# Regrouping of the intra-chunk score matmuls: four head pairs of one token tile per step, with matching changes to the score semaphore, the masking wait and the value matmuls' indexing

A Trainium2 kernel in raw Bass, reviewed for correctness before it was run.

## The reference

~~~python
import numpy as np
import jax
import jax.numpy as jnp
def _softmax(x, axis=-1):
    return jax.nn.softmax(x, axis=axis)
def _gelu(x):
    return jax.nn.gelu(x, approximate=True)
def _silu(x):
    return jax.nn.silu(x)
def _sigmoid(x):
    return jax.nn.sigmoid(x)
def _layernorm(x, axis=-1, eps=1e-05):
    m = jnp.mean(x, axis=axis, keepdims=True)
    v = jnp.var(x, axis=axis, keepdims=True)
    return (x - m) / jnp.sqrt(v + eps)
def _scatter_add(tgt, idx, src, axis=0):
    return tgt.at[idx].add(src)
def _segment_sum(src, seg, n):
    return jax.ops.segment_sum(src, seg, n)
kernel_name = 'mk_prb_d1_jaxref_r8_6e9a6e'
def setup_inputs(seed: int=0):
    np.random.seed(seed)
    _w = jnp.asarray
    def _L0_attn_setup():
        import jax, jax.numpy as jnp
        import numpy as np
        H = 16
        CHUNK = 64
        EPS = 1e-05
        def _forward(x, wq, wk, wv, wo, fq1_w, fq1_b, fq2_w, fq2_b, fk1_w, fk1_b, fk2_w, fk2_b, norm_w):
            B, L, D = x.shape
            dk = D // H
            def proj(w):
                return (x @ w.T).reshape(B, L, H, dk).transpose(0, 2, 1, 3)
            q, k, v = (proj(wq), proj(wk), proj(wv))
            q = (q @ fq1_w.T + fq1_b) * (q @ fq2_w.T + fq2_b)
            k = (k @ fk1_w.T + fk1_b) * (k @ fk2_w.T + fk2_b)
            scale = dk ** (-0.5)
            n = L // CHUNK
            qc = q.reshape(B, H, n, CHUNK, dk) * scale
            kc = k.reshape(B, H, n, CHUNK, dk)
            vc = v.reshape(B, H, n, CHUNK, dk)
            kv = jnp.einsum('bhncd,bhnce->bhnde', kc, vc)
            kv = jnp.cumsum(kv, axis=2)
            kv = jnp.concatenate([jnp.zeros_like(kv[:, :, :1]), kv[:, :, :-1]], axis=2)
            inter = jnp.einsum('bhncd,bhnde->bhnce', qc, kv)
            s = jnp.einsum('bhncd,bhnmd->bhncm', qc, kc)
            mask = jnp.tril(jnp.ones((CHUNK, CHUNK), bool))
            s = jnp.where(mask, s, 0.0)
            intra = jnp.einsum('bhncm,bhnmd->bhncd', s, vc)
            o = (inter + intra).reshape(B, H, L, dk)
            o = o * jax.lax.rsqrt(jnp.mean(o * o, axis=-1, keepdims=True) + EPS) * norm_w
            o = o.transpose(0, 2, 1, 3).reshape(B, L, D)
            return o @ wo.T
        key = jax.random.key(seed)
        ks = jax.random.split(key, 16)
        B, L, D = (2, 512, 256)
        dk = D // H
        g = 2 ** (-2.5)
        def xav(k, n):
            lim = g * np.sqrt(6.0 / (2 * n))
            return jax.random.uniform(k, (n, n), jnp.float32, -lim, lim)
        return {'x': jax.random.normal(ks[0], (B, L, D), jnp.float32), 'wq': xav(ks[1], D), 'wk': xav(ks[2], D), 'wv': xav(ks[3], D), 'wo': xav(ks[4], D), 'fq1_w': xav(ks[5], dk), 'fq1_b': jnp.zeros((dk,), jnp.float32), 'fq2_w': xav(ks[6], dk), 'fq2_b': jnp.zeros((dk,), jnp.float32), 'fk1_w': xav(ks[7], dk), 'fk1_b': jnp.zeros((dk,), jnp.float32), 'fk2_w': xav(ks[8], dk), 'fk2_b': jnp.zeros((dk,), jnp.float32), 'norm_w': jnp.ones((dk,), jnp.float32)}
    _L0_attn_in = _L0_attn_setup()
    def _L0_ffn_setup():
        import jax, jax.numpy as jnp
        import numpy as np
        TOP_P = 0.9
        S, B, H, I, E = (256, 4, 256, 512, 8)
        def _top_p_weights(probs, top_p):
            order = jnp.argsort(-probs, axis=-1)
            sp = jnp.take_along_axis(probs, order, axis=-1)
            cum = jnp.cumsum(sp, axis=-1)
            exceed = cum > top_p
            first_idx = jnp.argmax(exceed, axis=-1)
            first = jnp.arange(probs.shape[-1])[None, :] == first_idx[:, None]
            keep = ~exceed | first
            kept = jnp.where(keep, sp, 0.0)
            t_idx = jnp.arange(probs.shape[0])[:, None]
            return jnp.zeros_like(probs).at[t_idx, order].set(kept)
        key = jax.random.key(seed)
        ks = jax.random.split(key, 5)
        scale = 0.02
        return {'hidden_states': jax.random.normal(ks[0], (S, B, H), dtype=jnp.float32), 'router_w': jax.random.normal(ks[1], (E, H), dtype=jnp.float32) * scale, 'gate_w': jax.random.normal(ks[2], (E, I, H), dtype=jnp.float32) * scale, 'up_w': jax.random.normal(ks[3], (E, I, H), dtype=jnp.float32) * scale, 'down_w': jax.random.normal(ks[4], (E, H, I), dtype=jnp.float32) * scale}
    _L0_ffn_in = _L0_ffn_setup()
    _d = {'L0_attn_x': _L0_attn_in['x'], 'L0_attn_wq': _L0_attn_in['wq'], 'L0_attn_wk': _L0_attn_in['wk'], 'L0_attn_wv': _L0_attn_in['wv'], 'L0_attn_wo': _L0_attn_in['wo'], 'L0_attn_fq1_w': _L0_attn_in['fq1_w'], 'L0_attn_fq1_b': _L0_attn_in['fq1_b'], 'L0_attn_fq2_w': _L0_attn_in['fq2_w'], 'L0_attn_fq2_b': _L0_attn_in['fq2_b'], 'L0_attn_fk1_w': _L0_attn_in['fk1_w'], 'L0_attn_fk1_b': _L0_attn_in['fk1_b'], 'L0_attn_fk2_w': _L0_attn_in['fk2_w'], 'L0_attn_fk2_b': _L0_attn_in['fk2_b'], 'L0_attn_norm_w': _L0_attn_in['norm_w'], 'L0_ffn_router_w': _L0_ffn_in['router_w'], 'L0_ffn_gate_w': _L0_ffn_in['gate_w'], 'L0_ffn_up_w': _L0_ffn_in['up_w'], 'L0_ffn_down_w': _L0_ffn_in['down_w']}
    _x0 = _d['L0_attn_x']
    _d['L0_attn_x'] = jax.random.normal(jax.random.fold_in(jax.random.key(seed), 1), (16, 256, 256), dtype=_x0.dtype)
    del _x0
    return _d
def reference(L0_attn_x, L0_attn_wq, L0_attn_wk, L0_attn_wv, L0_attn_wo, L0_attn_fq1_w, L0_attn_fq1_b, L0_attn_fq2_w, L0_attn_fq2_b, L0_attn_fk1_w, L0_attn_fk1_b, L0_attn_fk2_w, L0_attn_fk2_b, L0_attn_norm_w, L0_ffn_router_w, L0_ffn_gate_w, L0_ffn_up_w, L0_ffn_down_w):
    def _L0_attn_ref(x, wq, wk, wv, wo, fq1_w, fq1_b, fq2_w, fq2_b, fk1_w, fk1_b, fk2_w, fk2_b, norm_w):
        import jax, jax.numpy as jnp
        import numpy as np
        H = 16
        CHUNK = 64
        EPS = 1e-05
        def _forward(x, wq, wk, wv, wo, fq1_w, fq1_b, fq2_w, fq2_b, fk1_w, fk1_b, fk2_w, fk2_b, norm_w):
            B, L, D = x.shape
            dk = D // H
            def proj(w):
                return (x @ w.T).reshape(B, L, H, dk).transpose(0, 2, 1, 3)
            q, k, v = (proj(wq), proj(wk), proj(wv))
            q = (q @ fq1_w.T + fq1_b) * (q @ fq2_w.T + fq2_b)
            k = (k @ fk1_w.T + fk1_b) * (k @ fk2_w.T + fk2_b)
            scale = dk ** (-0.5)
            n = L // CHUNK
            qc = q.reshape(B, H, n, CHUNK, dk) * scale
            kc = k.reshape(B, H, n, CHUNK, dk)
            vc = v.reshape(B, H, n, CHUNK, dk)
            kv = jnp.einsum('bhncd,bhnce->bhnde', kc, vc)
            kv = jnp.cumsum(kv, axis=2)
            kv = jnp.concatenate([jnp.zeros_like(kv[:, :, :1]), kv[:, :, :-1]], axis=2)
            inter = jnp.einsum('bhncd,bhnde->bhnce', qc, kv)
            s = jnp.einsum('bhncd,bhnmd->bhncm', qc, kc)
            mask = jnp.tril(jnp.ones((CHUNK, CHUNK), bool))
            s = jnp.where(mask, s, 0.0)
            intra = jnp.einsum('bhncm,bhnmd->bhncd', s, vc)
            o = (inter + intra).reshape(B, H, L, dk)
            o = o * jax.lax.rsqrt(jnp.mean(o * o, axis=-1, keepdims=True) + EPS) * norm_w
            o = o.transpose(0, 2, 1, 3).reshape(B, L, D)
            return o @ wo.T
        return _forward(x, wq, wk, wv, wo, fq1_w, fq1_b, fq2_w, fq2_b, fk1_w, fk1_b, fk2_w, fk2_b, norm_w)
    def _L0_ffn_ref(hidden_states, router_w, gate_w, up_w, down_w):
        import jax, jax.numpy as jnp
        import numpy as np
        TOP_P = 0.9
        S, B, H, I, E = (256, 4, 256, 512, 8)
        def _top_p_weights(probs, top_p):
            order = jnp.argsort(-probs, axis=-1)
            sp = jnp.take_along_axis(probs, order, axis=-1)
            cum = jnp.cumsum(sp, axis=-1)
            exceed = cum > top_p
            first_idx = jnp.argmax(exceed, axis=-1)
            first = jnp.arange(probs.shape[-1])[None, :] == first_idx[:, None]
            keep = ~exceed | first
            kept = jnp.where(keep, sp, 0.0)
            t_idx = jnp.arange(probs.shape[0])[:, None]
            return jnp.zeros_like(probs).at[t_idx, order].set(kept)
        s, b, h = hidden_states.shape
        x = hidden_states.reshape(-1, h)
        probs = jax.nn.softmax(x @ router_w.T, axis=-1)
        w = _top_p_weights(probs, TOP_P)
        out = jnp.zeros_like(x)
        n_exp = router_w.shape[0]
        for e in range(n_exp):
            g = jax.nn.silu(x @ gate_w[e].T)
            u = x @ up_w[e].T
            y = g * u @ down_w[e].T
            out = out + y * w[:, e:e + 1]
        return out.reshape(s, b, h)
    x = L0_attn_x
    xn = _layernorm(x, axis=-1)
    x = x + _L0_attn_ref(xn, L0_attn_wq, L0_attn_wk, L0_attn_wv, L0_attn_wo, L0_attn_fq1_w, L0_attn_fq1_b, L0_attn_fq2_w, L0_attn_fq2_b, L0_attn_fk1_w, L0_attn_fk1_b, L0_attn_fk2_w, L0_attn_fk2_b, L0_attn_norm_w) + _L0_ffn_ref(xn, L0_ffn_router_w, L0_ffn_gate_w, L0_ffn_up_w, L0_ffn_down_w)
    return x
_drawn_inputs = setup_inputs
def setup_inputs(seed=0):
    import zlib
    import numpy as np
    out = dict(_drawn_inputs(seed))
    spreads = {'L0_attn_fq1_b': (0.0, 0.8),
     'L0_attn_fq2_b': (0.0, 0.78),
     'L0_attn_fk1_b': (0.0, 0.698),
     'L0_attn_fk2_b': (0.0, 0.8),
     'L0_attn_norm_w': (1.0, 0.6)}
    factors = {'L0_attn_wq': 8.0,
     'L0_attn_wk': 7.375,
     'L0_attn_wv': 5.176,
     'L0_attn_wo': 5.184,
     'L0_attn_fq1_w': 7.765,
     'L0_attn_fq2_w': 8.0,
     'L0_attn_fk1_w': 8.0,
     'L0_attn_fk2_w': 7.218,
     'L0_ffn_router_w': 8.0,
     'L0_ffn_gate_w': 6.546,
     'L0_ffn_up_w': 6.46,
     'L0_ffn_down_w': 6.469}
    for name, (base, spread) in spreads.items():
        noise = np.random.default_rng([zlib.crc32(name.encode()), seed]).standard_normal(out[name].shape)
        drawn = base * np.exp(spread * noise) if base else spread * noise
        out[name] = jnp.asarray(drawn.astype(out[name].dtype))
    for name, factor in factors.items():
        out[name] = (out[name] * factor).astype(out[name].dtype)
    return out
~~~

## The kernel before

This version passed the check below.

Parts that the change does not touch are left out, as marked.

~~~python
from contextlib import ExitStack
import concourse.bass as bass
from concourse import mybir
from concourse.alu_op_type import AluOpType as ALU
F32 = mybir.dt.float32
F32R = mybir.dt.float32r
BF16 = mybir.dt.bfloat16
I32 = mybir.dt.int32
U32 = mybir.dt.uint32
ACT = mybir.ActivationFunctionType
X_AXIS = mybir.AxisListType.X
P = 128
NT = 4096
D = 256
KC = D // P
BLK = 512
NBLK = NT // BLK
TT = BLK // P
DK = 16
HH = P // DK
PAIRS = HH // 2
NE = 8
NI = 512
IC = NI // P
TOP_P = 0.9
LN_EPS = 1e-5
RMS_EPS = 1e-5
AUG = D + NE
FT = 256
SUB = FT // P
MAX_TILES = NT // FT
MIN_TILES = 2
WE = KC * NI * 2 + IC * D
PIECES = 8
PW = WE // PIECES
NPAIR = 2 * PAIRS
NS = 8
LAG = 2
DMA = 16
def pair(p):
    g = p % 2 * 2
    return p // 4, p // 2 % 2, (g, g + 1)
class Chain:
    def __init__(self, eng, sem, base=None):
        self.eng, self.sem, self.base, self.n = eng, sem, base, 0
    def link(self, ins):
        ins.then_inc(self.sem, 1)
        self.n += 1
        self.eng.wait_ge(self.sem, self.n if self.base is None else self.base + self.n)
class TileCounts:
    def __init__(self, eng, n_tiles):
        self.eng, self.n_tiles = eng, n_tiles
        self.present = eng.alloc_register("tiles_of_expert")
        self.following = eng.alloc_register("tiles_of_next")
        self.load_next(0)
        self.step()
    def load_next(self, e):
        n = self.eng.value_load(self.n_tiles[0:1, bass.ds(e, 1)], min_val=MIN_TILES, max_val=MAX_TILES)
        self.eng.reg_mov(self.following, n)
    def now(self):
        return self.eng.snap(self.present, min_val=MIN_TILES, max_val=MAX_TILES)
    def step(self):
        self.eng.reg_mov(self.present, self.following)
def build(nc, x, wqk_nat, small, wvr, wo, wffn, out):
    ctx = ExitStack()
    with ctx:
        def sb(name, shape, dt=F32):
            return ctx.enter_context(nc.sbuf_tensor(name, shape, dt))
        def ps(name, shape, dt=F32):
            return ctx.enter_context(nc.psum_tensor(name, shape, dt))
        def sem(name):
            return ctx.enter_context(nc.semaphore(name))
        x_blk = x.rearrange("(s t p) d -> s p t d", t=TT, p=P)
        out_blk = out.rearrange("(s t p) d -> s p t d", t=TT, p=P)
        table = nc.dram_tensor("gather_table", [NT, AUG], F32, kind="Internal").ap()
        table_blk = table.rearrange("(s t p) d -> s p t d", t=TT, p=P)
        ident = sb("ident", [P, P])
        head_mask = sb("head_mask", [P, HH, DK])
        head_mean = sb("head_mean", [P, P])
        causal = sb("causal", [P, P])
        before = sb("before", [P, P], BF16)
        ones_bf = sb("ones_bf", [P, P], BF16)
        lo_iota = sb("lo_iota", [P, P], BF16)
        hi_iota = sb("hi_iota", [P, NT // P], BF16)
        part = sb("part", [P, 1])
        lower_e = sb("lower_e", [P, NE, NE])
        parity = sb("parity", [P, 2])
        eps = sb("eps", [P, 1])
        bq2 = sb("bq2", [P, 1])
        smalls = sb("smalls", [P, 4 * DK + 5])
        wqk_hi = sb("wqk_hi", [P, 4, KC, D], F32R)
        wqk_lo = sb("wqk_lo", [P, 4, KC, D], F32R)
        wvr_hi = sb("wvr_hi", [P, KC, AUG], F32R)
        wvr_lo = sb("wvr_lo", [P, KC, AUG], F32R)
        wo_hi = sb("wo_hi", [P, KC, D], F32R)
        wo_lo = sb("wo_lo", [P, KC, D], F32R)
        feat = sb("feat", [P, 4, P])
# ... lines 98 to 110 left out
        def sb1(name, shape, dt=F32):
            return ph1.enter_context(nc.sbuf_tensor(name, shape, dt))
# ... lines 113 to 130 left out
        k = sb1("k", [P, 2, BLK])
        qz = sb1("qz", [P, 2, 2, BLK])
        k_tok = sb1("k_tok", [P, 2, 2, P])
        kv = sb1("kv", [P, 2, 2, P])
        vz = sb1("vz", [P, TT, 2 * PAIRS, 4, DK])
        s_sb = sb1("s_sb", [P, NS, 4, P])
        sq = sb1("sq", [P, 2, BLK])
        rstd_o = sb1("rstd_o", [P, 2, BLK])
# ... lines 139 to 162 left out
        def sb2(name, shape, dt=F32):
            return ph2.enter_context(nc.sbuf_tensor(name, shape, dt))
# ... lines 165 to 178 left out
        A = [ps(f"A{i}", [P, 512]) for i in range(4)]
        S_both = ps("S", [P, 2, 512])
        S = [S_both[:, i, :] for i in range(2)]
# ... lines 182 to 189 left out
        O = [ps(f"O{i}", [P, 512]) for i in range(2)]
        names = ("small_in vo_in natural masks counts feat_ok fused_ps fused_ok split_ok setup_dve setup_act "
                 "x_in xn_ok xt_ps xhi_ok xlo_ok lg_ok proj_ps t2_ok qk_ok qz_ok xstat_ok v_ps v_ok kt_ps kt_ok kv_ps kv_ok "
                 "s_ps s_ok pv_ps sq_ok ms_ps ro_ok var_ok rs0_ok ln_x_ok ln_o_ok on_ok onhi_ok onlo_ok wo_ps xr_in yout_free y_ok "
                 "ls_ok ex_ok sel_ok rank_ps rank_ok slot_ok lo_ok oh_ok idx_ps idx_ok w_ok table_in wtab_in "
                 "dve_step pool_step tab_ok w_in wsplit "
# ... lines 196 to 198 left out
        (small_in, vo_in, natural, masks, counts, feat_ok, fused_ps, fused_ok, split_ok, setup_dve, setup_act,
         x_in, xn_ok, xt_ps, xhi_ok, xlo_ok, lg_ok, proj_ps, t2_ok, qk_ok, qz_ok, xstat_ok, v_ps, v_ok, kt_ps, kt_ok, kv_ps, kv_ok,
         s_ps, s_ok, pv_ps, sq_ok, ms_ps, ro_ok, var_ok, rs0_ok, ln_x_ok, ln_o_ok, on_ok, onhi_ok, onlo_ok, wo_ps, xr_in, yout_free, y_ok,
         ls_ok, ex_ok, sel_ok, rank_ps, rank_ok, slot_ok, lo_ok, oh_ok, idx_ps, idx_ok, w_ok, table_in, wtab_in,
         dve_step, pool_step, tab_ok, w_in, wsplit,
# ... lines 204 to 209 left out
        def bank_gu(ic):
            return (A[1], A[2], A[3], S[0])[ic]
        block = ctx.enter_context(nc.Block())
        @block.sync
        def _(sp):
# ... lines 215 to 240 left out
            def next_weights(e):
                sp.wait_ge(wsplit, PIECES * e)
                sp.dma_start(w_raw[:, :], wffn[min(e, NE - 1)]).then_inc(w_in, DMA)
            first_half(0, True, True)
            with sp.Fori(0, NBLK - 3) as s:
                first_half(s + 1, False, True)
            first_half(NBLK - 2, False, False)
            first_half(NBLK - 1, False, False, True)
            sp.wait_ge(y_ok, 2 * NBLK)
            sp.dma_start(xr[:, :, :], x_blk[NBLK - 1]).then_inc(xr_in, DMA)
# ... lines 251 to 255 left out
        def _(pool):
# ... lines 257 to 280 left out
            g.memset(eps[:, :], RMS_EPS)
            g.iota(lo_iota[:, :], pattern=[[1, P]], base=0, channel_multiplier=0, allow_small_or_imprecise_dtypes=True)
            g.iota(hi_iota[:, :], pattern=[[P, NT // P]], base=0, channel_multiplier=0,
                   allow_small_or_imprecise_dtypes=True)
            g.iota(part[:, :], pattern=[[0, 1]], base=0, channel_multiplier=1, allow_small_or_imprecise_dtypes=True)
            g.iota(from_end[:, :], pattern=[[-P, TT]], base=NT - 1, channel_multiplier=-1,
                   allow_small_or_imprecise_dtypes=True)
            g.iota(tile_no[:, :], pattern=[[1, TT]], base=0, channel_multiplier=0,
                   allow_small_or_imprecise_dtypes=True)
            g.memset(base[:, :, :], 0.0)
            g.memset(idx_acc[:, :, :, :], 0.0)
            g.memset(vz[:, :, :, :, :], 0.0).then_inc(counts, 1)
            g.memset(yout[:, 0, 0:1], 0.0).then_inc(yout_free, DMA)
            def outputs_low(s, half):
                pool.wait_ge(onhi_ok, 2 * s + half + 1)
                g.tensor_tensor(on_lo[:, half, :], on[:, half, :], on_hi[:, half, :].bitcast(F32),
                                ALU.subtract).then_inc(onlo_ok, 1)
            def low_piece(par, c0):
                whi = w_hi[par][:, bass.ds(c0, PW)]
                g.tensor_tensor(w_lo[par][:, bass.ds(c0, PW)], w_raw[:, bass.ds(c0, PW)], whi.bitcast(F32),
                                ALU.subtract).then_inc(wsplit, 1)
            def add_rows():
                for sub, landed in enumerate((scattered_a, scattered_b)):
                    pool.indirect_dma_start(
                        out=out, out_offset=bass.IndirectOffsetOnAxis(ap=s_idx[:, sub:sub + 1], axis=0),
# ... lines 306 to 352 left out
            def scatter():
# ... lines 354 to 359 left out
                link(g.tensor_copy(s_idx[:, :], idx_all[:, bass.ds(pool.snap(col2, min_val=0, max_val=NE * (NT // P) - SUB), SUB)]))
                for sub, (scaled, landed) in enumerate(((ya_ok, scattered_a), (yd_ok, scattered_b))):
                    pool.wait_ge(scaled, n)
                    pool.sem_inc(pool_gate, 1)
# ... lines 364 to 394 left out
        def _(act):
# ... lines 396 to 414 left out
            def one_hot_tokens(s):
                act.wait_ge(slot_ok, s + 1)
                a.activation(oh_rhs[:, :, 0, :], oh_hi[:, :, :], ACT.Copy, scale=part[:, 0:1])
                for t in range(TT):
                    e = slice(t * NE, (t + 1) * NE)
                    last = a.activation(oh_rhs[:, e, 1, :], oh_hi[:, e, :], ACT.Copy, scale=tile_no[:, t:t + 1])
                last.then_inc(oh_ok, 1)
# ... lines 422 to 434 left out
            def queries_masked(s, half):
                act.wait_ge(qk_ok, 4 * s + half + 2)
                for par in range(2):
                    last = a.activation(qz[:, half, par, :], q[:, half, :], ACT.Copy, scale=parity[:, par:par + 1])
                last.then_inc(qz_ok, 1)
            def queries2(s, half):
                act.wait_ge(proj_ps, 4 * s + half + 2)
                a.activation(t2q[:, half, :], q_banks[half][1][:, :], ACT.Identity, bias=bq2[:, 0:1],
                             scale=DK ** -0.5).then_inc(t2_ok, 1)
            def high_piece(par, c0):
                a.activation(w_hi[par][:, bass.ds(c0, PW)], w_raw[:, bass.ds(c0, PW)], ACT.Copy).then_inc(whi_ok, 1)
            def values_out(s, t):
                act.wait_ge(v_ps, TT * s + (1, 3, 2, 4)[t])
# ... lines 448 to 492 left out
            token_rstd(0)
            norm_apply(0, True)
            for f in range(4):
                if f == 2:
# ... lines 497 to 503 left out
            queries_masked(0, 0)
            first_half(0, True, False)
            with act.Fori(0, NBLK - 2) as s:
                second_half(s, False)
                first_half(s + 1, False, False)
            second_half(NBLK - 2, False)
            first_half(NBLK - 1, False, True)
            second_half(NBLK - 1, True)
            act.wait_ge(w_in, DMA)
            for piece in range(PIECES // 2):
# ... lines 514 to 555 left out
                if split:
                    high_piece(1 - e_par, 6 * PW)
                    high_piece(1 - e_par, 7 * PW)
                act.reg_mov(wcol, t * (SUB * NE) + e)
                act.reg_add(done, done, 1)
            tokens_hi(0)
            token_weights(0)
            tiles = TileCounts(act, n_tiles)
            with act.Fori(0, NE // 2) as ep:
                for e_par in range(2):
                    n = tiles.now()
                    tiles.load_next(ep * 2 + (e_par + 1))
                    tile(ep * 2 + e_par, True)
                    with act.Fori(1, n):
                        tile(ep * 2 + e_par)
                    tiles.step()
            outputs_a(act.snap(done, min_val=0, max_val=NE * MAX_TILES))
        @block.vector
        def _(dve):
            v = nc.vector
            chain_reg = dve.alloc_register("dve_base")
            dve.reg_mov(chain_reg, 0)
            def norm_stats(s, chain):
                dve.wait_ge(x_in, DMA * s + DMA)
                for t in range(TT):
                    last = v.bn_stats(stats[:, t, :], xa[:, t, :])
                chain.link(last)
                dve.sem_inc(dve_gate, 1)
                for t in range(TT):
                    last = v.bn_aggr(mv[:, t, :], stats[:, t, :])
                chain.link(last)
                v.tensor_scalar(var_eps[:, :], mv[:, :, 1], LN_EPS, None, ALU.add).then_inc(var_ok, 1)
            def norm_refine(s, chain):
                dve.wait_ge(rs0_ok, s + 1)
                chain.link(v.tensor_tensor(newton[:, :], rstd_x[:, :], rstd_x[:, :], ALU.mult))
                chain.link(v.tensor_tensor(newton[:, :], newton[:, :], var_eps[:, :], ALU.mult))
                chain.link(v.tensor_scalar(newton[:, :], newton[:, :], -0.5, 1.5, ALU.mult, ALU.add))
                chain.link(v.tensor_tensor(rstd_x[:, :], rstd_x[:, :], newton[:, :], ALU.mult))
                v.scalar_tensor_tensor(nmr_x[:, :], mv[:, :, 0], -1.0, rstd_x[:, :], ALU.mult, ALU.mult).then_inc(xstat_ok, 1)
            def tokens_low(s, c, banks=xt_banks):
                dve.wait_ge(xhi_ok, KC * s + c + 1)
                v.tensor_tensor(xT_lo[:, c, :], banks[c][:, :], xT_hi[:, c, :].bitcast(F32), ALU.subtract).then_inc(xlo_ok, 1)
            def logits_out(s, half):
                dve.wait_ge(v_ok, TT * s + 2 * half + 2)
                v.tensor_copy(lg[:, half, :], values_banks[half][:, D:AUG])
                v.tensor_copy(lg[:, half + 2, :], values_banks[half + 2][:, D:AUG]).then_inc(lg_ok, 1)
            def queries(s, half):
                dve.wait_ge(t2_ok, 4 * s + half + 2)
                v.scalar_tensor_tensor(q[:, half, :], q_banks[half][0][:, :], smalls[:, 4 * DK:4 * DK + 1], t2q[:, half, :],
                                       ALU.add, ALU.mult).then_inc(qk_ok, 1)
            def keys(s, half):
                dve.wait_ge(t2_ok, 4 * s + (1, 4)[half])
                v.scalar_tensor_tensor(k[:, half, :], k_banks[half][0][:, :], smalls[:, 4 * DK + 2:4 * DK + 3],
                                       t2k[:, half, :], ALU.add, ALU.mult).then_inc(qk_ok, 1)
            def masked_scores(s, p):
                dve.wait_ge(s_ps, 2 * NPAIR * s + 2 * p + 2)
                v.tensor_tensor(s_sb[:, 2 * p % NS:2 * p % NS + 2, :, :].rearrange("p a n c -> p (a n) c"),
                                S_both[:, :, :].rearrange("p a (n c) -> p (a n) c", n=4),
                                causal[:, :].unsqueeze(1).to_broadcast([P, 8, P]), ALU.mult).then_inc(s_ok, 1)
            def softmax_head(s, chain):
                dve.wait_ge(lg_ok, 2 * s + 2)
                chain.link(v.tensor_reduce(mx[:, :], lg[:, :, :], axis=X_AXIS, op=ALU.max))
                v.tensor_tensor(ls[:, :, :], lg[:, :, :], mx[:, :].unsqueeze(2).to_broadcast([P, TT, NE]),
                                ALU.subtract).then_inc(ls_ok, 1)
            def softmax_tail(s, chain):
                dve.wait_ge(ex_ok, s + 1)
                chain.link(v.tensor_reduce(sm[:, :], ex[:, :, :], axis=X_AXIS, op=ALU.add))
                chain.link(v.reciprocal(sm[:, :], sm[:, :]))
                chain.link(v.tensor_tensor(pr[:, :, :], ex[:, :, :], sm[:, :].unsqueeze(2).to_broadcast([P, TT, NE]),
                                           ALU.mult))
            def choose(s, step, chain, first=False):
                pf = pr[:, :, :].unsqueeze(2).to_broadcast([P, TT, NE, NE])
                pe = pr[:, :, :].unsqueeze(3).to_broadcast([P, TT, NE, NE])
                if step == 0:
                    v.tensor_tensor(c_gt[:, :, :, :], pf, pe, ALU.is_gt)
                    chain.link(v.tensor_tensor(c_eq[:, :, :, :], pf, pe, ALU.is_equal))
                if step == 1:
                    chain.link(v.tensor_tensor(c_eq[:, :, :, :], c_eq[:, :, :, :],
                                               lower_e[:, :, :].unsqueeze(1).to_broadcast([P, TT, NE, NE]), ALU.mult))
                    chain.link(v.tensor_tensor(c_gt[:, :, :, :], c_gt[:, :, :, :], c_eq[:, :, :, :], ALU.add))
                if step == 2:
                    chain.link(v.tensor_tensor(c_gt[:, :, :, :], c_gt[:, :, :, :], pf, ALU.mult))
                    chain.link(v.tensor_reduce(cum[:, :, :], c_gt[:, :, :, :], axis=X_AXIS, op=ALU.add))
                    chain.link(v.tensor_scalar(keep[:, :, :], cum[:, :, :], TOP_P, None, ALU.is_le))
                    v.tensor_copy(sel[:, :, :], keep[:, :, :]).then_inc(sel_ok, 1)
                    if not first:
                        dve.wait_ge(wtab_in, DMA * s)
                    v.tensor_tensor(wgt[:, :, :], pr[:, :, :], keep[:, :, :], ALU.mult).then_inc(w_ok, 1)
            def slots(s, step, chain):
                if step == 0:
                    dve.wait_ge(rank_ps, s + 1)
                    for t in range(TT):
                        chain.link(v.tensor_tensor(base[:, t + 1, :], base[:, t, :],
                                                   rank_bank[:, TT * NE + t * NE:TT * NE + (t + 1) * NE], ALU.add))
                    v.tensor_tensor(slot[:, :, :], rank_bank[:, 0:TT * NE].rearrange("p (t e) -> p t e", t=TT),
                                    base[:, 0:TT, :], ALU.add).then_inc(rank_ok, 1)
                    return
                chain.link(v.tensor_scalar(keep[:, :, :], keep[:, :, :], -1.0, 1.0, ALU.mult, ALU.add))
                chain.link(v.tensor_tensor(keep[:, :, :], keep[:, :, :],
                                           from_end[:, :].unsqueeze(2).to_broadcast([P, TT, NE]), ALU.mult))
                dve.wait_ge(rank_ok, s + 1)
                chain.link(v.tensor_tensor(slot[:, :, :], slot[:, :, :], keep[:, :, :], ALU.add))
                chain.link(v.tensor_copy(slot_i[:, :, :], slot[:, :, :]))
                chain.link(v.tensor_scalar(lo_i[:, :, :], slot_i[:, :, :], P - 1, None, ALU.bitwise_and))
                twice = lambda a: a[:, :, :].rearrange("p t e -> p (t e)").unsqueeze(2).to_broadcast([P, TT * NE, 2])
                chain.link(v.tensor_copy(slot_lo[:, :, :], twice(lo_i)))
                chain.link(v.tensor_tensor(slot_hi[:, :, :], twice(slot), slot_lo[:, :, :], ALU.subtract))
                one_hot_rows(oh_hi, hi_iota, slot_hi, slice(0, TT * NE)).then_inc(slot_ok, 1)
                v.tensor_scalar(from_end[:, :], from_end[:, :], float(-BLK), None, ALU.add)
                chain.link(v.tensor_copy(base[:, 0, :], base[:, TT, :]))
            def one_hot_rows(table, numbers, slots2, rows):
                n, m = rows.stop - rows.start, numbers.shape[1] // 2
                return v.tensor_tensor(
                    table[:, rows, :].rearrange("p n (m two) -> p n m two", two=2),
                    numbers[:, :].rearrange("p (m two) -> p m two", two=2).unsqueeze(1).to_broadcast([P, n, m, 2]),
                    slots2[:, rows, :].unsqueeze(2).to_broadcast([P, n, m, 2]), ALU.is_equal)
            def one_hot(s, part):
                n = TT * NE // 2
                ins = one_hot_rows(oh_lo, lo_iota, slot_lo, slice(part * n, part * n + n))
                if part == 1:
                    ins.then_inc(lo_ok, 1)
# ... lines 677 to 701 left out
            def first_low_piece(piece):
                dve.wait_ge(whi_ok, piece + 1)
                cols = slice(piece * PW, (piece + 1) * PW)
                v.tensor_tensor(w_lo[0][:, cols], w_raw[:, cols], w_hi[0][:, cols].bitcast(F32),
                                ALU.subtract).then_inc(wsplit, 1)
# ... lines 707 to 764 left out
            norm_refine(0, chain)
            for par in range(2):
                last = v.tensor_reduce(parity[:, par:par + 1], head_mask[:, par:HH:2, 0:1].rearrange("p h d -> p d h"),
                                       axis=X_AXIS, op=ALU.add)
            v.tensor_scalar(bq2[:, :], smalls[:, 4 * DK + 1:4 * DK + 2], DK ** -0.5, None,
# ... lines 770 to 790 left out
            queries(0, 0)
            first_half(0, True, False, chain)
            dve.reg_mov(chain_reg, chain.n)
            with dve.Fori(0, NBLK - 2) as s:
# ... lines 795 to 799 left out
            second_half(NBLK - 2, False, chain)
            first_half(NBLK - 1, False, True, chain)
            second_half(NBLK - 1, True, chain)
            chain.link(v.tensor_scalar(cum[0:1, 0, :], base[0:1, 0, :], float(FT - 1), None, ALU.add))
            chain.link(v.tensor_copy(cnt_i[:, :], cum[0:1, 0, :]))
# ... lines 805 to 832 left out
            def outputs_b(t):
# ... lines 834 to 837 left out
                v.tensor_scalar(ybuf[:, 1, :], O[1][:, 0:D], w_tok[:, bass.ds(c + NE, 1)], None, ALU.mult).then_inc(yd_ok, 1)
            def low_piece(par, piece, n):
                dve.wait_ge(whi_ok, n + (piece + 1))
                cols = slice(piece * PW, (piece + 1) * PW)
                v.tensor_tensor(w_lo[par][:, cols], w_raw[:, cols], w_hi[par][:, cols].bitcast(F32),
                                ALU.subtract).then_inc(wsplit, 1)
            def tile(e, split=False):
                t = dve.snap(done, min_val=0, max_val=NE * MAX_TILES - 1)
                outputs_b(t)
                if split:
                    low_piece(1 - e_par, 0, (e + 1) * PIECES)
                    low_piece(1 - e_par, 1, (e + 1) * PIECES)
                for ic in range(IC):
                    dve.wait_ge(silu_ok, t * IC + (ic + 1))
                    v.tensor_tensor(h[:, ic, :], sg[:, ic, :], bank_gu(ic)[:, FT:2 * FT], ALU.mult).then_inc(h_free, 1)
                    if split:
                        low_piece(1 - e_par, 2 + ic, (e + 1) * PIECES)
                    if ic == IC - 1:
                        tokens_lo(t + 1)
                    dve.wait_ge(hhi_ok, t * IC + (ic + 1))
                    v.tensor_tensor(h_lo[:, ic, :], h[:, ic, :], h_hi[:, ic, :].bitcast(F32),
                                    ALU.subtract).then_inc(hlo_ok, 1)
                if split:
                    low_piece(1 - e_par, 6, (e + 1) * PIECES)
                    low_piece(1 - e_par, 7, (e + 1) * PIECES)
                dve.reg_mov(wcol, t * (SUB * NE) + e)
                dve.reg_add(done, done, 1)
            tokens_lo(0)
            tiles = TileCounts(dve, n_tiles)
            with dve.Fori(0, NE // 2) as ep:
                for e_par in range(2):
                    n = tiles.now()
                    tiles.load_next(ep * 2 + (e_par + 1))
                    tile(ep * 2 + e_par, True)
                    with dve.Fori(1, n):
                        tile(ep * 2 + e_par)
                    tiles.step()
            outputs_b(dve.snap(done, min_val=0, max_val=NE * MAX_TILES))
        @block.tensor
        def _(pe):
            mm = nc.tensor.matmul
            def product(out_ap, l_hi, l_lo, r_hi, r_lo, n, k):
                mm(out_ap, l_hi, r_hi, start=(k == 0), stop=False)
                mm(out_ap, l_hi, r_lo, start=False, stop=False)
                return mm(out_ap, l_lo, r_hi, start=False, stop=(k == n - 1))
            def transposes(s, c, banks=xt_banks):
                pe.wait_ge(xn_ok, s + 1)
                for t in range(TT):
                    last = nc.tensor.transpose(banks[c][:, t * P:(t + 1) * P], xna[:, t, c * P:(c + 1) * P], ident[:, :])
                last.then_inc(xt_ps, 1)
            def project(bank, f, half):
                w = slice(half * P, (half + 1) * P)
                for c in range(KC):
                    last = product(bank[:, :], wqk_hi[:, f, c, w], wqk_lo[:, f, c, w], xT_hi[:, c, :], xT_lo[:, c, :], KC, c)
                return last
            def values_logits(s, t):
                tok = slice(t * P, (t + 1) * P)
                for c in range(KC):
                    o = product(values_banks[t][:, 0:AUG], xT_hi[:, c, tok], xT_lo[:, c, tok],
                                wvr_hi[:, c, :], wvr_lo[:, c, :], KC, c)
                o.then_inc(v_ps, 1)
            def scores(s, p, first=False):
                half, chunk, gs = pair(p)
                if p == 4:
                    pe.wait_ge(qk_ok, 4 * s + 4)
                if p == 0 or p == 4:
                    pe.wait_ge(qz_ok, 2 * s + half + 1)
                if p or not first:
                    pe.wait_ge(s_ok, NPAIR * s + p)
                for n in range(2):
                    t = n * 2 + chunk
                    tok = slice(t * P, (t + 1) * P)
                    for b, g in enumerate(gs):
                        rows = slice(32 * g, 32 * g + 32)
                        last = mm(S[b][:, n * 2 * P:(n + 1) * 2 * P], k[rows, half, tok], qz[rows, half, :, tok],
                                  start=True, stop=True, tile_position=(32 * g, 0))
                        if n == 1:
                            last.then_inc(s_ps, 1)
            def values(s, quad, first=False):
                half, chunk = quad // 2, quad % 2
                if quad == 0 and not first:
                    pe.wait_ge(on_ok, 2 * s - 1)
                if quad == 0:
                    pe.wait_ge(v_ok, TT * s + 2)
                if quad == 1:
                    pe.wait_ge(v_ok, TT * s + TT)
                if chunk == 1:
                    pe.wait_ge(kv_ok, 2 * s + half + 1)
                    for b in range(2):
                        second = slice((2 * b + 1) * P, (2 * b + 2) * P)
                        mm(O[half][:, second], kv[:, half, b, :], q[:, half, second], start=False, stop=True,
                           skip_group_check=True)
                pe.wait_ge(s_ok, NPAIR * s + 2 * (quad + 1))
                for n in range(4):
                    t, par = n // 2 * 2 + chunk, n % 2
                    for g in range(PAIRS):
                        w = vz[:, t, half * PAIRS + g, 2 * par:2 * par + 2, :].rearrange("p a d -> p (a d)")
                        last = mm(O[half][32 * g:32 * g + 32, t * P:(t + 1) * P], w, s_sb[:, (PAIRS * quad + g) % NS, n, :],
                                  start=(chunk == 0 and n == 0), stop=True, skip_group_check=True, tile_position=(0, 32 * g))
                last.then_inc(pv_ps, 1)
            def mean_squares(s, half):
                pe.wait_ge(sq_ok, 2 * s + half + 1)
                mm(ms_bank[:, :], head_mean[:, :], sq[:, half, :], start=True, stop=True).then_inc(ms_ps, 1)
            def slot_tokens(s):
                pe.wait_ge(oh_ok, s + 1)
                pe.wait_ge(lo_ok, s + 1)
                for e in range(NE):
                    for t in range(TT):
                        n = t * NE + e
                        o = mm(idx_bank[:, e * 64:(e + 1) * 64], oh_lo[:, n, :],
                               oh_rhs[:, n, :, :].rearrange("p a n -> p (a n)"), start=(t == 0), stop=(t == TT - 1))
                o.then_inc(idx_ps, 1)
            def output_projection(s, i):
                pe.wait_ge(onlo_ok, 2 * s + 2)
                for t in (2 * i, 2 * i + 1):
                    tok = slice(t * P, (t + 1) * P)
                    for half in range(2):
                        o = product(wo_banks[i][:, t % 2 * D:(t % 2 + 1) * D], on_hi[:, half, tok], on_lo[:, half, tok],
                                    wo_hi[:, half, :], wo_lo[:, half, :], 2, half)
                o.then_inc(wo_ps, 1)
            def keys_by_token(s, half):
                pe.wait_ge(qk_ok, 4 * s + (1, 4)[half])
                for b in range(2):
                    tok = slice(2 * b * P, (2 * b + 1) * P)
                    o = nc.tensor.transpose(kt_banks[half][:, b * P:(b + 1) * P], k[:, half, tok], ident[:, :])
                o.then_inc(kt_ps, 1)
            def state(s, half):
                pe.wait_ge(kt_ok, 2 * s + half + 1)
                for b in range(2):
                    rhs = vz[:, 2 * b, half * PAIRS:(half + 1) * PAIRS, 0:4:3, :]
                    o = mm(kt_banks[half][:, (2 + b) * P:(3 + b) * P], k_tok[:, half, b, :], rhs, start=True, stop=True)
                o.then_inc(kv_ps, 1)
            def ranks(s):
                pe.wait_ge(sel_ok, s + 1)
                chosen = sel[:, :, :].rearrange("p t e -> p (t e)")
                mm(rank_bank[:, 0:TT * NE], before[:, :], chosen, start=True, stop=True)
                mm(rank_bank[:, TT * NE:2 * TT * NE], ones_bf[:, :], chosen, start=True, stop=True).then_inc(rank_ps, 1)
            def first_half(s, first):
                pe.wait_ge(qk_ok, 4 * s + 1)
                if first:
                    pe.wait_ge(split_ok, 2)
                values_logits(s, 0)
                values_logits(s, 2)
                pe.wait_ge(qk_ok, 4 * s + 2)
                scores(s, 0, first)
                if not first:
                    mean_squares(s - 1, 1)
                    pe.wait_ge(ln_o_ok, 2 * s)
                values_logits(s, 1)
                values_logits(s, 3)
                pe.wait_ge(lg_ok, 2 * s + 1)
                keys_by_token(s, 0)
                scores(s, 1)
# ... lines 991 to 1039 left out
            for f in range(4):
                pe.wait_ge(feat_ok, f + 1)
                for kc in range(KC):
                    for hc in range(2):
                        last = mm(A[f][:, kc * D + hc * P:kc * D + hc * P + P], nat[:, f // 2, hc, kc * P:(kc + 1) * P],
                                  feat[:, f, :], start=True, stop=True)
                last.then_inc(fused_ps, 1)
                if f == 1:
# ... lines 1048 to 1053 left out
            for banks, f in ((k_banks[0], 2), (q_banks[0], 0)):
                project(banks[0], f, 0)
                project(banks[1], f + 1, 0).then_inc(proj_ps, 1)
            first_half(0, True)
            with pe.Fori(0, NBLK - 2) as s:
                second_half(s, False)
                first_half(s + 1, False)
            second_half(NBLK - 2, False)
            first_half(NBLK - 1, False)
            second_half(NBLK - 1, True)
            pe.wait_ge(ln_o_ok, 2 * NBLK - 1)
            mean_squares(NBLK - 1, 1)
# ... lines 1066 to 1083 left out
            with pe.Fori(0, NE // 2) as ep:
                for par in range(2):
                    n = tiles.now()
                    tiles.load_next(ep * 2 + (par + 1))
                    pe.wait_ge(wsplit, ep * (2 * PIECES) + PIECES * (par + 1))
                    pe.sem_inc(pe_gate, 1)
                    with pe.Fori(0, n):
                        t = pe.snap(done)
                        pe.wait_ge(glo_ok, t + 1)
                        for ic in range(IC):
                            pe.wait_ge(h_free, t * IC + (ic + 1))
                            for m in range(2):
                                for c in range(KC):
                                    w = slice(m * KC * NI + c * NI + ic * P, m * KC * NI + c * NI + (ic + 1) * P)
                                    last = product(bank_gu(ic)[:, m * FT:(m + 1) * FT], w_hi[par][:, w], w_lo[par][:, w],
                                                   gT_hi[:, c, :], gT_lo[:, c, :], KC, c)
                            last.then_inc(gu_ps, 1)
# ... lines 1101 to 1103 left out
                        for ic in range(IC):
                            pe.wait_ge(hlo_ok, t * IC + (ic + 1))
                            w = slice(down0 + ic * D, down0 + (ic + 1) * D)
                            for sub in range(SUB):
                                tok = slice(sub * P, (sub + 1) * P)
                                last = product(O[sub][:, 0:D], h_hi[:, ic, tok], h_lo[:, ic, tok],
                                               w_hi[par][:, w], w_lo[par][:, w], IC, ic)
                                if ic == IC - 1:
                                    last.then_inc(y_ps, 1)
                        pe.reg_add(done, done, 1)
                    tiles.step()
def kernel(**inputs):
# ... lines 1116 to 1120 left out
    heads = lambda v: np.tile(v, (HH, 1))
# ... lines 1122 to 1134 left out
    args = {n: nc.dram_tensor(n, v.shape, mybir.dt.from_np(v.dtype), kind="ExternalInput").ap()
            for n, v in arrays.items()}
    out = nc.dram_tensor("out", [NT, D], F32, kind="ExternalOutput").ap()
    build(nc, out=out, **args)
    r = run_bass_kernel_spmd(nc, [arrays], core_ids=[0])
    return r.results[0]["out"].reshape(inputs["L0_attn_x"].shape)
~~~

## The change

Each score step used to run two head pairs over two token tiles, so only two of the four 32-row strips of the PE array were in use at a time. The new step takes one token tile and all four head pairs, giving each pair its own row strip so that four K=32 matmuls can overlap. Steps still fill both S banks, so the masking instruction keeps its shape. Each matmul now signals `s_ps`, and `values` reads `s_sb` through the new order of token tile and pair.

~~~diff
--- before.py
+++ after.py
@@ -36,11 +36,11 @@
 NPAIR = 2 * PAIRS
 NS = 8
 LAG = 2
 DMA = 16
-def pair(p):
-    g = p % 2 * 2
-    return p // 4, p // 2 % 2, (g, g + 1)
+def step_of(p):
+    chunk, n = p // 2 % 2, p % 2
+    return p // 4, n * 2 + chunk
 class Chain:
     def __init__(self, eng, sem, base=None):
         self.eng, self.sem, self.base, self.n = eng, sem, base, 0
     def link(self, ins):
@@ -607,9 +607,9 @@
                 dve.wait_ge(t2_ok, 4 * s + (1, 4)[half])
                 v.scalar_tensor_tensor(k[:, half, :], k_banks[half][0][:, :], smalls[:, 4 * DK + 2:4 * DK + 3],
                                        t2k[:, half, :], ALU.add, ALU.mult).then_inc(qk_ok, 1)
             def masked_scores(s, p):
-                dve.wait_ge(s_ps, 2 * NPAIR * s + 2 * p + 2)
+                dve.wait_ge(s_ps, PAIRS * (NPAIR * s + p + 1))
                 v.tensor_tensor(s_sb[:, 2 * p % NS:2 * p % NS + 2, :, :].rearrange("p a n c -> p (a n) c"),
                                 S_both[:, :, :].rearrange("p a (n c) -> p (a n) c", n=4),
                                 causal[:, :].unsqueeze(1).to_broadcast([P, 8, P]), ALU.mult).then_inc(s_ok, 1)
             def softmax_head(s, chain):
@@ -896,24 +896,20 @@
                     o = product(values_banks[t][:, 0:AUG], xT_hi[:, c, tok], xT_lo[:, c, tok],
                                 wvr_hi[:, c, :], wvr_lo[:, c, :], KC, c)
                 o.then_inc(v_ps, 1)
             def scores(s, p, first=False):
-                half, chunk, gs = pair(p)
+                half, t = step_of(p)
                 if p == 4:
                     pe.wait_ge(qk_ok, 4 * s + 4)
                 if p == 0 or p == 4:
                     pe.wait_ge(qz_ok, 2 * s + half + 1)
                 if p or not first:
                     pe.wait_ge(s_ok, NPAIR * s + p)
-                for n in range(2):
-                    t = n * 2 + chunk
-                    tok = slice(t * P, (t + 1) * P)
-                    for b, g in enumerate(gs):
-                        rows = slice(32 * g, 32 * g + 32)
-                        last = mm(S[b][:, n * 2 * P:(n + 1) * 2 * P], k[rows, half, tok], qz[rows, half, :, tok],
-                                  start=True, stop=True, tile_position=(32 * g, 0))
-                        if n == 1:
-                            last.then_inc(s_ps, 1)
+                tok = slice(t * P, (t + 1) * P)
+                for g in (0, 2, 1, 3):
+                    rows = slice(32 * g, 32 * g + 32)
+                    mm(S[g // 2][:, g % 2 * 2 * P:(g % 2 + 1) * 2 * P], k[rows, half, tok], qz[rows, half, :, tok],
+                       start=True, stop=True, tile_position=(32 * g, 0)).then_inc(s_ps, 1)
             def values(s, quad, first=False):
                 half, chunk = quad // 2, quad % 2
                 if quad == 0 and not first:
                     pe.wait_ge(on_ok, 2 * s - 1)
@@ -931,9 +927,9 @@
                 for n in range(4):
                     t, par = n // 2 * 2 + chunk, n % 2
                     for g in range(PAIRS):
                         w = vz[:, t, half * PAIRS + g, 2 * par:2 * par + 2, :].rearrange("p a d -> p (a d)")
-                        last = mm(O[half][32 * g:32 * g + 32, t * P:(t + 1) * P], w, s_sb[:, (PAIRS * quad + g) % NS, n, :],
+                        last = mm(O[half][32 * g:32 * g + 32, t * P:(t + 1) * P], w, s_sb[:, (2 * (2 * quad + n // 2) + g // 2) % NS, g % 2 * 2 + par, :],
                                   start=(chunk == 0 and n == 0), stop=True, skip_group_check=True, tile_position=(0, 32 * g))
                 last.then_inc(pv_ps, 1)
             def mean_squares(s, half):
                 pe.wait_ge(sq_ok, 2 * s + half + 1)
~~~

## The check

The check is the build for the chip, then a run in the instruction-level simulator with its race detector on. The run must end, and the outputs must be finite and agree with the reference within bounds. The ways it can end:

A. it passes
B. a data race: two accesses to the same memory (SBUF, PSUM or DRAM) that nothing orders, a PSUM bank conflict among them
C. a semaphore race: a wait that different increments can meet, or an increment or clear that is not ordered with a wait and can change what the wait sees
D. deadlock or hang: instructions wait on each other for ever, whether the build finds the cycle, the simulator stops, or the run times out
E. NaN or inf turns up in an output or on the way
F. wrong values: finite, but they differ from the reference by more than the check allows
G. a read of memory that was never written or still holds another tile's data, or an access out of bounds
H. the build refuses the kernel: no space, an operand or instruction that the hardware rules do not allow, or a check of the builder such as low-precision accumulation
I. the chip stops the program with an error

## The review, before the run

**Layout.** `step_of(p)` gives half = p//4 and t = 2*(p%2) + chunk, with chunk = p//2%2. Pair g writes `S[g // 2]` at column g%2*256. The moving operand `qz[rows, half, :, tok]` lays par 0 and par 1 side by side, 128 columns each. `masked_scores` copies this to slot 2p%8 + g//2, inner index g%2*2 + par.

`values` has quad = 2*half + chunk and n//2 = p%2, so p = 2*quad + n//2. Its index `(2 * (2 * quad + n // 2) + g // 2) % NS, g % 2 * 2 + par` is the same place. Example: quad 1, n=2, g=3 gives p=3, slot 7, inner 2. Step 3 handles t=3 and puts g=3 par 0 there. Values agree.

**Counts on s_ps.** Each step makes four increments, and `PAIRS * (NPAIR * s + p + 1)` is 4(8s+p+1). The first wait is 4, the last of block 0 is 32, and the last of block 7 is 256. Step p+1 cannot increment early, because `pe.wait_ge(s_ok, NPAIR * s + p)` makes it follow the masking of step p. No wait can be met by increments of another step. No cycle is added.

**s_sb reuse.** Step p+4 overwrites the slots of step p. Both steps of a quad are still consumed by the whole `values(quad)`, and the call order around it is unchanged. `values` waits for `NPAIR * s + 2 * (quad + 1)`, which covers both steps.

**S against DVE.** The DVE read follows all four matmuls, and the next PE write follows `s_ok`. Each step still writes both banks in full, so no column is read unwritten.

**Inputs.** The `qk_ok` and `qz_ok` waits cover a whole half on all 128 partitions. Using all four row groups at p=0 therefore needs no new wait.

**Written bits.** Every score matmul is its own group with `start=True, stop=True`. Clearing a neighbour's bits does not remove its data, and the old code also issued two starts per bank.

**PE against PE in one S bank.** This place deserves the least trust. The old step sent row group g to its own bank: for gs = (0,1), g=0 always wrote S[0] and g=1 always wrote S[1]. The second matmul into a bank came from the same row strip, so the PE serialised the two.

The new order `for g in (0, 2, 1, 3)` with `tile_position=(32 * g, 0)` issues:
- rows 0-31 to S[0], columns 0-255
- rows 64-95 to S[1], columns 0-255
- rows 32-63 to S[0], columns 256-511
- rows 96-127 to S[1], columns 256-511

The first and third use disjoint row strips, so neither holds the other back. Both write all 128 partitions of one bank. Alternating banks only puts one short issue between them: the Trainium skill's page "TensorE: Matmul & The Clock Gate" gives about 4 ns between starts of packed tiles, while 256 columns stream for over 100 ns even in a single pass. The same overlap exists between g=2 and g=3 in S[1].

Disjoint columns do not help. The skill's page "PSUM — Partial Sum Buffer" says different row tiles may not access one bank at the same time, that software must order them, and that such writes into one bank and quadrant raise a collision. No semaphore or wait stands between these matmuls. The four increments on `s_ps` only order them against DVE.

The old code signalled once per row strip, while `values`, whose column tiles all use the full 128 rows, signals only on its last matmul. That suggests row strips are treated as unordered agents, so a race detector that follows banks should flag the pair in the first `scores(0, 0, True)`. The doubt is whether the detector compares two writes from the same engine.

Operand rules are otherwise as before: K=32, M=128, N=256, row strip matching the operands' start partition.

A 0.32, B 0.57, C 0.02, D 0.01, E 0.01, F 0.02, G 0.01, H 0.02, I 0.02

Forecast: B

## The result

The version failed with a data race.

~~~text
PsumBankConflict: PSUM bank conflict (core 0): PE WRITE(S) and the earlier PE WRITE(S) both use PSUM bank 4, partitions 0-31, and nothing orders them: the earlier instruction is PE instruction #61 and engine PE is only synchronized with PE instructions through #48. PSUM collision: two Tensor Engine matmuls from different row tiles (stationary operands at SBUF partitions 0 and 32, tiling mode 32x128) write the same PSUM bank quadrant (partitions 0-127 and 0-127) without ordering. The PE array runs different row tiles of one tiling mode concurrently; on trn2 this is NRT error 1004 (PSUM_COLLISION) at 4 or more fp32 columns per matmul and silently wrong sums at 1-2 columns. Order the two with a semaphore wait, or put them on different banks. (neuron-cc's scheduler fences such pairs, in a pass concourse does not run; Tile serializes the accesses to each PSUM bank.)
Prior Instruction I-2325 :  PE Matmult wait:S[qz_ok]>=1 out=[dt.float32@S_set:[[1024, 128], [1, 256]]] in=[dt.float32@qz_set:[[2048, 32], [512, 2], [1, 128]], dt.float32@k_set:[[1024, 32], [1, 128]]] start_tensor_calc=True stop_tensor_calc=True tile_size=(32, 128) tile_position=(0, 0)  update:S[s_ps]++1
Current Instruction I-2327 :  PE Matmult out=[dt.float32@S_set+256:[[1024, 128], [1, 256]]] in=[dt.float32@qz_set+65536:[[2048, 32], [512, 2], [1, 128]], dt.float32@k_set+32768:[[1024, 32], [1, 128]]] start_tensor_calc=True stop_tensor_calc=True tile_size=(32, 128) tile_position=(32, 0)  update:S[s_ps]++1
~~~

## Why

**The fault.** The new `scores` sends four row strips of the PE array into two PSUM banks, with nothing between the matmuls to order them. These are the lines:

- `for g in (0, 2, 1, 3):`
- `mm(S[g // 2][:, g % 2 * 2 * P:(g % 2 + 1) * 2 * P], k[rows, half, tok], qz[rows, half, :, tok],`
- `start=True, stop=True, tile_position=(32 * g, 0)).then_inc(s_ps, 1)`

Strips g=0 and g=1 both write `S[0]`, in columns 0-255 and 256-511. Strips g=2 and g=3 do the same in `S[1]`. Each output covers all 128 partitions, so two strips in one bank share every quadrant.

**How the message comes about.** The prior instruction waits for `qz_ok` >= 1. The code waits for `2 * s + half + 1`, which is 1 only at s=0, half 0, so this is `scores(0, 0, True)`. That instruction has `tile_position=(0, 0)` and writes `S_set` from offset 0, which is g=0.

The current instruction has `tile_position=(32, 0)` and writes `S_set+256`, which is g=1. Its operands start at `qz_set+65536` and `k_set+32768`, that is 32 rows of 2048 and 32 rows of 1024, so they begin at partition 32.

A row of `S_both` is 1024 fp32 and a bank is 512, so offsets 0 and 256 lie in one bank. The tool names it bank 4.

Between the two, the code issues only the g=2 matmul and no wait. The increments of `s_ps` order the matmuls against the DVE wait in `masked_scores`. They do not order one PE row strip against another unless PE itself waits, on them or on a signal that follows them such as `s_ok`. Hence "engine PE is only synchronized with PE instructions through #48", while the prior write is #61.

**Why the old version passed.** With `gs` equal to (0, 1) or (2, 3), `S[b]` took one strip per step. Both token tiles of that step went through the same strip. A different strip reached the bank only in the next step, behind `pe.wait_ge(s_ok, NPAIR * s + p)`, which follows the masking of both banks.

**Lines that have nothing to do with it.** The new threshold `PAIRS * (NPAIR * s + p + 1)` matches four increments per step. The new `s_sb` index in `values` agrees with the layout that `masked_scores` copies. `step_of` enumerates the tiles correctly. These were checked by arithmetic only. The run shown stopped at the conflict and says nothing about values.

**Repair (not run).** No repaired version was run. Reordering the loop cannot help, because four strips in two banks always leave two strips in one bank.

A small change keeps the layout and adds one PE wait before g=1:

`if g == 1: pe.wait_ge(s_ps, PAIRS * (NPAIR * s + p) + 2)`

When it is met, g=0 and g=2 have both completed. That orders g=1 after g=0 in `S[0]` and g=3 after g=2 in `S[1]`. It cannot block for ever, because both increments come from matmuls issued earlier on PE. It would be a true ordering and not a way round the check, and it is one of the two cures that the message offers.

The cost is that at most two strips overlap, as before the change, and that PE waits for completion in the middle of each step. Keeping all four together with outputs on all 128 partitions needs four banks for scores; otherwise the old grouping can be restored. The old grouping is the only form shown to pass.

**Not settled.** The evidence does not show whether the g=2 and g=3 pair would be reported next, though the code gives it the same form. It also does not show whether anything else fails after this point.

## On a chip

Yes, it would do harm: the Trainium skill's page "PSUM — Partial Sum Buffer" states that TensorE writes from different row tiles of one tiling mode into one bank and quadrant were measured to raise error 1004 at four or more fp32 columns per matmul. Each matmul here writes 256 columns, and the tool message says the same. No chip run of this kernel is shown.

## The review in hindsight

The review named the right letter and the right pair, down to the first call, `scores(0, 0, True)`. The deciding step was listing strip, bank and columns for each of the four matmuls in issue order, then observing: "The first and third use disjoint row strips, so neither holds the other back."

It compared this with the old code, where a bank received one strip per step. It also rejected two tempting defences: that the columns are disjoint, and that alternating banks separates the writes. The message confirms both rejections, since it reports offsets 0 and 256 of one bank with one alternating matmul between them in the code.

The remaining doubt, "whether the detector compares two writes from the same engine", kept A at 0.32. The code hinted at the answer only indirectly, so that doubt was fair. The count and index checks that it closed were not contradicted by the run.

## What to carry to other kernels

When small-K matmuls are regrouped to run in more row strips of the PE array at once, write down strip, bank and quadrant for every matmul between two waits. Two different row strips of one tiling mode must not write one bank and quadrant without a semaphore wait or an explicit drain on PE between them, even in disjoint columns and even though both are TensorE instructions in program order. An increment provides that order only if PE waits for it before the second matmul, directly or through a signal that follows it; check that each pair of concurrent strips has different banks or quadrants, or such a wait or an explicit drain on PE between them.
